# A change to a kernel

A Trainium2 kernel in raw Bass. Each change is traced through the code before it is run; then its result is given, and at the end why.

## The inputs

The reference program's inputs, by name, type and shape:

~~~text
x: float32 [32, 32, 256]
itok_B_0_7: int32 [32]
fside_8xS_0: float32 [8, 32]
L0_cond_weights: float32 [8, 32, 32]
L0_ffn_gate_w: float32 [256, 768]
L0_ffn_up_w: float32 [256, 768]
L0_ffn_down_w: float32 [768, 256]
L0_ffn_gate_scale: float32 [768]
L0_ffn_up_scale: float32 [768]
L0_ffn_down_scale: float32 [256]
~~~

## The kernel

This version passes the check below.

~~~python
from contextlib import ExitStack
import concourse.bass as bass
from concourse import mybir
ALU = mybir.AluOpType
ACT = mybir.ActivationFunctionType
BF16 = mybir.dt.bfloat16
F32 = mybir.dt.float32
F32R = mybir.dt.float32r
I32 = mybir.dt.int32
U32 = mybir.dt.uint32
P = 128
def adaln_ffn(
    nc: bass.Bass,
    x: bass.AP,
    subjects: bass.AP,
    consts: bass.AP,
    weights: bass.AP,
    down_scale: bass.AP,
    out: bass.AP,
):
    B, C, T = out.shape
    D = C
    N = 8
    J = P // C
    G = B // J
    KC = T // P
    IC = weights.shape[0]
    HALVES = 2
    TOK = B * D // HALVES
    GH = G // HALVES
    GU = 2 * KC * P
    WCOL = GU + T
    STEPS = IC * HALVES
    LAG = 2
    SLOTS = 4
    BITS = 3
    PAIRS = N // 2
    LAST = 2
    LO_ROW = 32
    WARM = (8, 2, 1, 1)
    STEP = [(i, n) for i in range(IC - 3) for n in range(HALVES)] + [(i, n) for n in range(HALVES)
                                                                     for i in range(IC - 3, IC)]
    HALF_DONE = [max(s for s, (_, m) in enumerate(STEP) if m == n) for n in range(HALVES)]
    assert TOK == 512 and B * C == G * P and weights.shape[2] == WCOL
    EXPONENT = 0x7F800000
    LEAST = 2.0 ** -6
    BELOW = 1.0 - 2.0 ** -15
    SHIFT = 2.0 ** (23 - 3)
    BIAS = N * D
    SCALES = BIAS + D
    CONSTS = SCALES + 2 * IC
    FLAT = G
    out_rows = out.rearrange("(g j) c t -> (j c) g t", j=J)
    with ExitStack() as ctx:
        def sb(name, shape, dt=F32):
            return ctx.enter_context(nc.sbuf_tensor(name, shape, dt))
        def ps(name, shape):
            return ctx.enter_context(nc.psum_tensor(name, shape, F32))
        def sem(name):
            return ctx.enter_context(nc.semaphore(name))
        x_sb = sb("x_sb", [P, G, T])
        subj_i = sb("subj_i", [P, G + B], I32)
        const_in = sb("const_in", [P, CONSTS])
        cond_rep = const_in[:, 0:BIAS].rearrange("p (q e d) -> p q e d", e=2, d=D)
        bias_in = const_in[:, BIAS:BIAS + D]
        scale_col = const_in[:, SCALES:CONSTS]
        down_sc = sb("down_sc", [P, T])
        w_in = sb("w_in", [P, IC, WCOL])
        w_big = sb("w_big", [P, IC, WCOL])
        w_q = sb("w_q", [P, IC, WCOL], F32R)
        bit_of = sb("bit_of", [P, BITS], I32)
        iota_p = sb("iota_p", [P, 1])
        big_least = sb("big_least", [P, 1])
        warm = sb("warm", [P, P], BF16)
        ones_f = sb("ones_f", [P, P])
        ones_r = sb("ones_r", [P, P], F32R)
        pick_b = sb("pick_b", [P, B])
        cond_bd = sb("cond_bd", [P, G, P])
        bits_sb = sb("bits_sb", [P, BITS - 1, G], I32)
        bias_r = sb("bias_r", [P, D], F32R)
        bias_tok = sb("bias_tok", [P, B, D], F32R)
        h_hi = sb("h_hi", [P, HALVES, KC, TOK], F32R)
        h_lo = sb("h_lo", [P, HALVES, KC, TOK], F32R)
        silu = sb("silu", [P, 2, TOK])
        fuse = sb("fuse", [P, SLOTS, TOK])
        f_hi = sb("f_hi", [P, SLOTS, TOK], F32R)
        f_lo = sb("f_lo", [P, SLOTS, TOK], F32R)
        y_sc = sb("y_sc", [P, G, T])
        res = sb("res", [P, G, T])
        acc = ps("acc", [P, 4, 512])
        gu = ps("gu", [P, 2, 2, 512])
        gu_flat = gu.rearrange("p s w c -> p (s w c)")
        warm_ps = gu[:, 0, 0]
        tree = [gu_flat[:, at:at + 512].rearrange("p (q g d) -> p q g d", g=GH, d=D) for at in (512 + 256, 3 * 512)]
        bits = [acc[:, 3, 0:G].bitcast(I32), bits_sb[:, 0], bits_sb[:, 1]]
        subj_in = sem("subj_in")
        const_ld = sem("const_ld")
        down_sc_ld = sem("down_sc_ld")
        x_ld = [sem(f"x_ld{n}") for n in range(HALVES)]
        w_ld = [sem(f"w_ld{i}") for i in range(IC)]
        w_down_ld = sem("w_down_ld")
        warm_set = sem("warm_set")
        iota_made = sem("iota_made")
        ones_set = sem("ones_set")
        least_set = sem("least_set")
        bit_set = sem("bit_set")
        bd_zeroed = sem("bd_zeroed")
        bits_made = sem("bits_made")
        bias_pick_made = sem("bias_pick_made")
        tree_even = [sem(f"tree_even{n}") for n in range(HALVES)]
        tree_level = [sem(f"tree_level{n}") for n in range(HALVES)]
        cond_placed = [sem(f"cond_placed{n}") for n in range(HALVES)]
        bias_hi_made = sem("bias_hi_made")
        bias_lo_made = sem("bias_lo_made")
        bias_placed = sem("bias_placed")
        ones_made = sem("ones_made")
        h_made = sem("h_made")
        h_hi_made = sem("h_hi_made")
        h_lo_made = sem("h_lo_made")
        quant_power = sem("quant_power")
        quant_big = sem("quant_big")
        sum_dve = sem("sum_dve")
        sum_pool = sem("sum_pool")
        quant_dve = sem("quant_dve")
        quant_pool = sem("quant_pool")
        gate_made = sem("gate_made")
        up_made = sem("up_made")
        silu_made = sem("silu_made")
        fuse_made = sem("fuse_made")
        f_hi_made = sem("f_hi_made")
        f_lo_made = sem("f_lo_made")
        down_made = sem("down_made")
        y_made = sem("y_made")
        y_scaled = sem("y_scaled")
        res_dve = sem("res_dve")
        res_pool = sem("res_pool")
        stored = sem("stored")
        block = ctx.enter_context(nc.Block())
        GATE = KC * P
        BIGS = ((0, 0, GU), (1, 0, WCOL), (0, GU, WCOL)) + tuple((i, 0, WCOL) for i in range(2, IC))
        DVE_PIECES = ((0, 0, GATE),) + tuple((i, 0, WCOL) for i in range(2, IC))
        POOL_PIECES = ((0, GATE, GU), (1, 0, GU), (0, GU, WCOL), (1, GU, WCOL))
        def big_count(i, lo):
            return 1 + [b for b, (t, l, h) in enumerate(BIGS) if t == i and l <= lo < h][0]
        def wait_quant(eng, i, lo):
            for pieces, done in ((DVE_PIECES, quant_dve), (POOL_PIECES, quant_pool)):
                for e, (t, l, h) in enumerate(pieces):
                    if t == i and l <= lo < h:
                        eng.wait_ge(done, e + 1)
        @block.sync
        def _(sp):
            def load_x(n):
                sp.dma_start(x_sb[:, n * GH:(n + 1) * GH], x[n]).then_inc(x_ld[n], 16)
            def load_w(i):
                sp.dma_start(w_in[:, i], weights[i]).then_inc(w_ld[i], 16)
            sp.dma_start(const_in[:], consts).then_inc(const_ld, 16)
            load_x(0)
            sp.dma_start(w_in[:, 0, 0:GU], weights[0, :, 0:GU]).then_inc(w_ld[0], 16)
            load_x(1)
            load_w(1)
            sp.dma_start(w_in[:, 0, GU:WCOL], weights[0, :, GU:WCOL]).then_inc(w_down_ld, 16)
            for i in range(2, IC):
                load_w(i)
            sp.dma_start(down_sc[:], down_scale.partition_broadcast(P)).then_inc(down_sc_ld, 16)
            def store(m0, m1):
                sp.dma_start(out_rows[:, m0:m1], res[:, m0:m1]).then_inc(stored, 16)
            sp.wait_ge(res_pool, 2)
            store(0, 2)
            sp.wait_ge(res_pool, 3)
            sp.wait_ge(res_dve, 1)
            store(2, 4)
            sp.wait_ge(res_pool, 4)
            sp.wait_ge(res_dve, 2)
            store(4, 6)
            sp.wait_ge(res_dve, 4)
            store(7, 8)
            sp.wait_ge(stored, 16 * 5)
        @block.scalar
        def _(act):
            act.dma_start(subj_i[:], subjects).then_inc(subj_in, 16)
            def big(b):
                i, lo, hi = BIGS[b]
                act.wait_ge(quant_power, b + 1)
                nc.scalar.activation(w_big[:, i, lo:hi], w_big[:, i, lo:hi], ACT.Relu, bias=big_least[:],
                                     scale=BELOW * SHIFT).then_inc(quant_big, 1)
            nc.scalar.preload_act_table(ACT.Silu)
            act.wait_ge(const_ld, 16)
            nc.scalar.copy(tree[0][:, 2:PAIRS], cond_rep[:, 2:PAIRS, 0].unsqueeze(2).to_broadcast([P, 2, GH, D])
                           ).then_inc(tree_even[0], 1)
            nc.scalar.copy(tree[1], cond_rep[:, :, 0].unsqueeze(2).to_broadcast([P, PAIRS, GH, D])
                           ).then_inc(tree_even[1], 1)
            def place(n):
                groups = slice(n * GH, (n + 1) * GH)
                act.wait_ge(tree_level[n], BITS)
                for j in range(0, 2):
                    rows = slice(j * C, (j + 1) * C)
                    nc.scalar.copy(cond_bd[rows, groups, j * D:(j + 1) * D],
                                   tree[n][rows, 0]).then_inc(cond_placed[n], 1)
            def high_of_h(n, k):
                act.wait_ge(h_made, KC * n + k + 1)
                nc.scalar.copy(h_hi[:, n, k], acc[:, KC * n + k]).then_inc(h_hi_made, 1)
            act.wait_ge(bd_zeroed, 1)
            act.wait_ge(least_set, 1)
            place(0)
            high_of_h(0, 0)
            place(1)
            high_of_h(0, 1)
            big(0)
            high_of_h(1, 0)
            big(1)
            high_of_h(1, 1)
            big(2)
            def silu_of(s):
                act.wait_ge(gate_made, s + 1)
                if s >= 2:
                    act.wait_ge(fuse_made, s - 1)
                i = STEP[s][0]
                nc.scalar.activation(silu[:, s % 2], gu[:, s % 2, 0], ACT.Silu,
                                     scale=scale_col[:, i:i + 1]).then_inc(silu_made, 1)
            def round_of(s, cols, count):
                act.wait_ge(fuse_made, count)
                if s >= SLOTS:
                    act.wait_ge(down_made, s - SLOTS + 1)
                nc.scalar.copy(f_hi[:, s % SLOTS, cols], fuse[:, s % SLOTS, cols]).then_inc(f_hi_made, 1)
            for s in range(STEPS):
                silu_of(s)
                if s < STEPS - 1:
                    round_of(s, slice(0, TOK), s + 1)
                if s < 2:
                    big(s + 3)
                elif s in (3, 4):
                    big(s + 2)
            for q in range(LAST):
                round_of(STEPS - 1, slice(q * TOK // LAST, (q + 1) * TOK // LAST), STEPS + q)
            act.wait_ge(res_dve, 3)
            act.dma_start(out_rows[:, 6:7], res[:, 6:7]).then_inc(stored, 16)
        @block.gpsimd
        def _(pool):
            nc.gpsimd.iota(iota_p[:], [[0, 1]], base=0, channel_multiplier=1,
                           allow_small_or_imprecise_dtypes=True).then_inc(iota_made, 1)
            pool.wait_ge(iota_made, 1)
            nc.gpsimd.iota(iota_p[LO_ROW:2 * LO_ROW], [[0, 1]], base=0, channel_multiplier=1,
                           allow_small_or_imprecise_dtypes=True).then_inc(iota_made, 1)
            pool.wait_ge(iota_made, 2)
            pool.wait_ge(const_ld, 16)
            nc.gpsimd.tensor_copy(bias_r[:], bias_in).then_inc(bias_hi_made, 1)
            pool.wait_ge(bias_hi_made, 1)
            nc.gpsimd.tensor_tensor(bias_r[LO_ROW:2 * LO_ROW], bias_in[LO_ROW:2 * LO_ROW],
                                    bias_r[LO_ROW:2 * LO_ROW].bitcast(F32), ALU.subtract).then_inc(bias_lo_made, 1)
            pool.wait_ge(bias_pick_made, 1)
            pool.wait_ge(bias_lo_made, 1)
            for n in range(HALVES):
                batches = slice(n * TOK // D, (n + 1) * TOK // D)
                shape = [P, TOK // D, D]
                nc.gpsimd.tensor_tensor(bias_tok[:, batches], pick_b[:, batches].unsqueeze(2).to_broadcast(shape),
                                        bias_r[:].bitcast(F32).unsqueeze(1).to_broadcast(shape),
                                        ALU.mult).then_inc(bias_placed, 1)
            for e, (i, lo, hi) in enumerate(POOL_PIECES):
                pool.wait_ge(quant_big, big_count(i, lo))
                nc.gpsimd.tensor_tensor(w_in[:, i, lo:hi], w_in[:, i, lo:hi], w_big[:, i, lo:hi],
                                        ALU.add).then_inc(sum_pool, 1)
                pool.wait_ge(sum_pool, e + 1)
                nc.gpsimd.tensor_tensor(w_q[:, i, lo:hi], w_in[:, i, lo:hi], w_big[:, i, lo:hi],
                                        ALU.subtract).then_inc(quant_pool, 1)
            for n in range(HALVES):
                pool.wait_ge(x_ld[n], 16)
            for m, scaled, lows in ((0, 1, 0), (1, 1, STEPS - 1), (2, 2, STEPS + LAST - 1), (4, 3, STEPS + LAST - 1)):
                pool.wait_ge(y_scaled, scaled)
                if lows:
                    pool.wait_ge(f_lo_made, lows)
                nc.gpsimd.tensor_tensor(res[:, m], y_sc[:, m], x_sb[:, m], ALU.add).then_inc(res_pool, 1)
        @block.vector
        def _(dve):
            def power(i, lo=0, hi=WCOL):
                dve.wait_ge(w_down_ld if i == 0 and lo == GU else w_ld[i], 16)
                nc.vector.tensor_scalar(w_big[:, i, lo:hi].bitcast(U32), w_in[:, i, lo:hi].bitcast(U32), EXPONENT,
                                        0, ALU.bitwise_and, ALU.bitwise_or).then_inc(quant_power, 1)
            def add_big(e):
                i, lo, hi = DVE_PIECES[e]
                dve.wait_ge(quant_big, big_count(i, lo))
                nc.vector.tensor_tensor(w_in[:, i, lo:hi], w_in[:, i, lo:hi], w_big[:, i, lo:hi],
                                        ALU.add).then_inc(sum_dve, 1)
            def take_big(e):
                i, lo, hi = DVE_PIECES[e]
                dve.wait_ge(sum_dve, e + 1)
                nc.vector.tensor_tensor(w_q[:, i, lo:hi], w_in[:, i, lo:hi], w_big[:, i, lo:hi],
                                        ALU.subtract).then_inc(quant_dve, 1)
            nc.vector.memset(warm[:].bitcast(U32), 0).then_inc(warm_set, 1)
            nc.vector.memset(ones_f[:], 1.0).then_inc(ones_set, 1)
            nc.vector.memset(big_least[:], LEAST * SHIFT).then_inc(least_set, 1)
            for k in range(BITS):
                nc.vector.memset(bit_of[:, k:k + 1], 1 << k).then_inc(bit_set, 1)
            nc.vector.memset(cond_bd[:], 0.0).then_inc(bd_zeroed, 1)
            dve.wait_ge(ones_set, 1)
            nc.vector.tensor_copy(ones_r[:], ones_f[:]).then_inc(ones_made, 1)
            dve.wait_ge(subj_in, 16)
            dve.wait_ge(bit_set, BITS)
            nc.vector.tensor_tensor(bits[0], subj_i[:, 0:G], bit_of[:, 0:1].to_broadcast([P, G]),
                                    ALU.bitwise_and).then_inc(bits_made, 1)
            nc.vector.tensor_tensor(bits_sb[:], subj_i[:, 0:G].unsqueeze(1).to_broadcast([P, BITS - 1, G]),
                                    bit_of[:, 1:BITS].unsqueeze(2).to_broadcast([P, BITS - 1, G]),
                                    ALU.bitwise_and).then_inc(bits_made, 1)
            dve.wait_ge(iota_made, 2)
            nc.vector.tensor_tensor(pick_b[:], subj_i[:, FLAT:FLAT + B], iota_p[:].to_broadcast([P, B]),
                                    ALU.is_equal).then_inc(bias_pick_made, 1)
            def select(n):
                groups = slice(n * GH, (n + 1) * GH)
                for k in range(BITS):
                    left = PAIRS >> k
                    if k == 0:
                        dve.wait_ge(tree_even[n], 2 - n)
                        to = tree[n]
                        data = cond_rep[:, :, 1].unsqueeze(2).to_broadcast([P, PAIRS, GH, D])
                    else:
                        dve.wait_ge(tree_level[n], k)
                        step = 1 << (k - 1)
                        to = tree[n][:, 0:PAIRS:2 * step]
                        data = tree[n][:, step:PAIRS:2 * step]
                    mask = bits[k][:, groups].unsqueeze(1).unsqueeze(3).to_broadcast([P, left, GH, D])
                    nc.vector.copy_predicated(to, mask, data).then_inc(tree_level[n], 1)
            def place(n):
                groups = slice(n * GH, (n + 1) * GH)
                dve.wait_ge(tree_level[n], BITS)
                for j in range(2, J):
                    rows = slice(j * C, (j + 1) * C)
                    nc.vector.tensor_copy(cond_bd[rows, groups, j * D:(j + 1) * D],
                                          tree[n][rows, 0]).then_inc(cond_placed[n], 1)
            dve.wait_ge(const_ld, 16)
            nc.vector.tensor_copy(tree[0][:, 0:2], cond_rep[:, 0:2, 0].unsqueeze(2).to_broadcast([P, 2, GH, D])
                                  ).then_inc(tree_even[0], 1)
            dve.wait_ge(bits_made, 2)
            select(0)
            dve.wait_ge(bd_zeroed, 1)
            place(0)
            select(1)
            place(1)
            power(0, 0, GU)
            def rest_of_h(n, k):
                dve.wait_ge(h_hi_made, KC * n + k + 1)
                nc.vector.tensor_tensor(h_lo[:, n, k], acc[:, KC * n + k], h_hi[:, n, k].bitcast(F32),
                                        ALU.subtract).then_inc(h_lo_made, 1)
            rest_of_h(0, 0)
            add_big(0)
            take_big(0)
            rest_of_h(0, 1)
            power(1)
            power(0, GU, WCOL)
            rest_of_h(1, 0)
            rest_of_h(1, 1)
            def fuse_of(s, cols):
                dve.wait_ge(up_made, s + 1)
                dve.wait_ge(silu_made, s + 1)
                if s >= SLOTS:
                    dve.wait_ge(f_lo_made, s - SLOTS + 1)
                i = STEP[s][0]
                nc.vector.scalar_tensor_tensor(
                    fuse[:, s % SLOTS, cols], gu[:, s % 2, 1, cols], scale_col[:, IC + i:IC + i + 1],
                    silu[:, s % 2, cols], ALU.mult, ALU.mult).then_inc(fuse_made, 1)
            def rest_of(s, cols, count):
                dve.wait_ge(f_hi_made, count)
                if s >= SLOTS:
                    dve.wait_ge(down_made, s - SLOTS + 1)
                nc.vector.tensor_tensor(f_lo[:, s % SLOTS, cols], fuse[:, s % SLOTS, cols],
                                        f_hi[:, s % SLOTS, cols].bitcast(F32),
                                        ALU.subtract).then_inc(f_lo_made, 1)
            whole = slice(0, TOK)
            def scale_y(m0, m1):
                col = (m0 % 2) * T
                nc.vector.tensor_tensor(y_sc[:, m0:m1],
                                        acc[:, m0 // 2, col:col + (m1 - m0) * T].rearrange("p (m t) -> p m t", t=T),
                                        down_sc[:].unsqueeze(1).to_broadcast([P, m1 - m0, T]),
                                        ALU.mult).then_inc(y_scaled, 1)
            def add_x(m, count):
                dve.wait_ge(y_scaled, count)
                nc.vector.tensor_tensor(res[:, m], y_sc[:, m], x_sb[:, m], ALU.add).then_inc(res_dve, 1)
            for s in range(STEPS - 1):
                fuse_of(s, whole)
                if s == 0:
                    power(2)
                elif s == 3:
                    power(4)
                elif s in (1, 2):
                    add_big(s)
                elif s in (4, 5):
                    add_big(s - 1)
                elif s == STEPS - 2:
                    dve.wait_ge(down_sc_ld, 16)
                    dve.wait_ge(down_made, HALF_DONE[0] + 1)
                    scale_y(0, 2)
                    scale_y(2, 4)
                rest_of(s, whole, s + 1)
                if s == 0:
                    power(3)
                elif s == 3:
                    power(5)
                elif s in (1, 2):
                    take_big(s)
                elif s in (4, 5):
                    take_big(s - 1)
            pieces = [slice(q * TOK // LAST, (q + 1) * TOK // LAST) for q in range(LAST)]
            for q in range(LAST):
                fuse_of(STEPS - 1, pieces[q])
            for q in range(LAST):
                rest_of(STEPS - 1, pieces[q], STEPS + q)
            for n in range(HALVES):
                dve.wait_ge(x_ld[n], 16)
            add_x(3, 2)
            dve.wait_ge(y_made, 2)
            scale_y(4, 6)
            dve.wait_ge(y_made, 4)
            scale_y(6, 8)
            add_x(5, 3)
            add_x(6, 4)
            add_x(7, 4)
        @block.tensor
        def _(pe):
            def keep_warm(count):
                for _ in range(count):
                    nc.tensor.matmul(warm_ps, warm[:], warm[:].unsqueeze(1).to_broadcast([P, TOK // P, P]), start=True, stop=True)
            pe.wait_ge(warm_set, 1)
            keep_warm(WARM[0])
            for k in range(BITS):
                pe.wait_ge(tree_level[0], k + 1)
                keep_warm(WARM[k + 1])
            for n in range(HALVES):
                pe.wait_ge(cond_placed[n], J)
                pe.wait_ge(x_ld[n], 16)
                for k in range(KC):
                    bank = acc[:, KC * n + k]
                    for g in range(GH):
                        nc.tensor.matmul(bank[:, g * P:(g + 1) * P], x_sb[:, n * GH + g, k * P:(k + 1) * P],
                                         cond_bd[:, n * GH + g], start=(g == 0), stop=False,
                                         skip_group_check=True)
                    if k == 0:
                        pe.wait_ge(ones_made, 1)
                        pe.wait_ge(bias_placed, n + 1)
                    nc.tensor.matmul(bank, ones_r[:], bias_tok[:, n * TOK // D:(n + 1) * TOK // D],
                                     start=False, stop=True, skip_group_check=True).then_inc(h_made, 1)
            GU_ORDER = (((0, 0), (1, 0), (0, 1), (1, 1)), ((0, 0), (0, 1), (1, 0), (1, 1)))
            def gate_up(s):
                i, n = STEP[s]
                if s >= 2:
                    pe.wait_ge(silu_made, s - 1)
                wait_quant(pe, i, 0)
                for v, part in GU_ORDER[s < 2]:
                    h, h_sem = ((h_hi, h_hi_made), (h_lo, h_lo_made))[v]
                    if part == 1 and v == 0 and i == 0:
                        wait_quant(pe, i, GATE)
                    if part == 1 and v == 0 and s >= 2:
                        pe.wait_ge(fuse_made, s - 1)
                    for k in range(KC):
                        if s < 2:
                            pe.wait_ge(h_sem, KC * n + k + 1)
                        col = (part * KC + k) * P
                        last = nc.tensor.matmul(gu[:, s % 2, part], w_q[:, i, col:col + P], h[:, n, k],
                                                start=(v == 0 and k == 0), stop=(v == 1 and k == KC - 1))
                    if v == 1:
                        last.then_inc((gate_made, up_made)[part], 1)
            def down_tile(s, v, m):
                i, n = STEP[s]
                tile = n * GH + m
                return nc.tensor.matmul(acc[:, tile // 2, (tile % 2) * T:(tile % 2 + 1) * T],
                                        (f_hi, f_lo)[v][:, s % SLOTS, m * P:(m + 1) * P], w_q[:, i, GU:WCOL],
                                        start=(i == 0 and v == 0 and tile % 2 == 0),
                                        stop=(i == IC - 1 and v == 1), skip_group_check=True)
            def down(s):
                i, n = STEP[s]
                wait_quant(pe, i, GU)
                pe.wait_ge(f_hi_made, s + 1)
                for m in range(GH):
                    down_tile(s, 0, m)
                pe.wait_ge(f_lo_made, s + 1)
                for m in range(GH):
                    last = down_tile(s, 1, m)
                last.then_inc(down_made, 1)
            for s in range(STEPS):
                gate_up(s)
                if s >= LAG:
                    down(s - LAG)
            def down_both(s, m):
                down_tile(s, 0, m)
                return down_tile(s, 1, m)
            def down_last(m):
                pe.wait_ge(f_lo_made, STEPS + m * LAST // GH)
                down_both(STEPS - 1, m).then_inc(y_made, 1)
            wait_quant(pe, STEP[STEPS - 2][0], GU)
            wait_quant(pe, STEP[STEPS - 1][0], GU)
            pe.wait_ge(f_lo_made, STEPS - 1)
            down_both(STEPS - 2, 0)
            down_both(STEPS - 2, 1)
            down_both(STEPS - 2, 2)
            down_last(0)
            down_last(1)
            down_both(STEPS - 2, 3)
            down_last(2)
            down_last(3)
def _layouts(inputs):
    import numpy as np
    x = np.asarray(inputs["x"])
    subjects = np.asarray(inputs["itok_B_0_7"]).reshape(-1)
    bias = np.asarray(inputs["fside_8xS_0"])
    cond = np.asarray(inputs["L0_cond_weights"])
    gate, up, down = (np.asarray(inputs[f"L0_ffn_{n}_w"]) for n in ("gate", "up", "down"))
    scales = [np.asarray(inputs[f"L0_ffn_{n}_scale"]) for n in ("gate", "up")]
    b, c, t = x.shape
    n, _, d = cond.shape
    j = P // c
    g = b // j
    kc, ic = t // P, gate.shape[1] // P
    halves = x.reshape(2, g // 2, j, c, t).transpose(0, 2, 3, 1, 4).reshape(2, P, g // 2, t)
    own = np.repeat(subjects.reshape(g, j).T, c, axis=0)
    subj = np.concatenate([own, np.tile(subjects[None], (P, 1))], axis=1)
    cond_rows = np.tile(cond.transpose(1, 0, 2).reshape(c, n * d), (j, 1))
    bias_rows = np.zeros((P, d), bias.dtype)
    bias_rows[0:n] = bias
    bias_rows[32:32 + n] = bias
    scale_cols = np.concatenate([s.reshape(ic, P).T for s in scales], axis=1)
    consts = np.concatenate([cond_rows, bias_rows, scale_cols], axis=1)
    parts = [w.reshape(kc, P, ic, P).transpose(2, 1, 0, 3).reshape(ic, P, kc * P) for w in (gate, up)]
    weights = np.concatenate([*parts, down.reshape(ic, P, t)], axis=2)
    return {"x": halves, "subjects": subj, "consts": consts, "weights": weights,
            "down_scale": np.asarray(inputs["L0_ffn_down_scale"])}
def kernel(**inputs):
    import numpy as _np
    import concourse.bacc as _bacc
    from concourse import mybir as _mybir
    from concourse.bass_utils import run_bass_kernel_spmd as _run
    nc = _bacc.Bacc("TRN2", target_bir_lowering=False, num_devices=1)
    arrays, args = {}, []
    for name, a in _layouts(inputs).items():
        a = _np.ascontiguousarray(a)
        arrays[f"in_{name}_dram"] = a
        args.append(nc.dram_tensor(f"in_{name}_dram", a.shape, _mybir.dt.from_np(a.dtype), kind="ExternalInput").ap())
    shape = _np.asarray(inputs["x"]).shape
    args.append(nc.dram_tensor("out_0_dram", shape, _mybir.dt.float32, kind="ExternalOutput").ap())
    adaln_ffn(nc, *args)
    r = _run(nc, [arrays], core_ids=[0])
    return r.results[0]["out_0_dram"]
~~~

## The check

Each version is built for the chip and then run in the instruction-level simulator with its race detector on. The run must end, and the outputs must be finite and agree with the reference within bounds. A version can fail by a data race, a semaphore race, a deadlock, NaN or inf, wrong values, a read of memory that it has not written, or a refusal by the build. The simulator fills memory that was never written with NaN and refuses most reads of bytes that still belong to an earlier tile.

## Change 1, to the kernel above

~~~diff
--- before.py
+++ after.py
@@ -15,11 +15,12 @@
     subjects: bass.AP,
     consts: bass.AP,
     weights: bass.AP,
-    down_scale: bass.AP,
+    x_by_time: bass.AP,
     out: bass.AP,
 ):
-    B, C, T = out.shape
-    D = C
+    _, _, GH, T = x.shape
+    C = D = 32
+    B = out.shape[1] // D
     N = 8
     J = P // C
     G = B // J
@@ -27,7 +28,7 @@
     IC = weights.shape[0]
     HALVES = 2
     TOK = B * D // HALVES
-    GH = G // HALVES
+    TB = T // P
     GU = 2 * KC * P
     WCOL = GU + T
     STEPS = IC * HALVES
@@ -38,8 +39,9 @@
     LAST = 2
     LO_ROW = 32
     WARM = (8, 2, 1, 1)
-    STEP = [(i, n) for i in range(IC - 3) for n in range(HALVES)] + [(i, n) for n in range(HALVES)
-                                                                     for i in range(IC - 3, IC)]
+    PIECES = [slice(q * TOK // LAST, (q + 1) * TOK // LAST) for q in range(LAST)]
+    STEP = [(i, n) for i in range(IC - 2) for n in range(HALVES)] + [(i, n) for n in range(HALVES)
+                                                                     for i in range(IC - 2, IC)]
     HALF_DONE = [max(s for s, (_, m) in enumerate(STEP) if m == n) for n in range(HALVES)]
     assert TOK == 512 and B * C == G * P and weights.shape[2] == WCOL
     EXPONENT = 0x7F800000
@@ -48,9 +50,9 @@
     SHIFT = 2.0 ** (23 - 3)
     BIAS = N * D
     SCALES = BIAS + D
-    CONSTS = SCALES + 2 * IC
+    CONSTS = SCALES + 2 * IC + TB
     FLAT = G
-    out_rows = out.rearrange("(g j) c t -> (j c) g t", j=J)
+    out_rows = out.rearrange("(b p) c -> p b c", p=P)
     with ExitStack() as ctx:
         def sb(name, shape, dt=F32):
             return ctx.enter_context(nc.sbuf_tensor(name, shape, dt))
@@ -63,8 +65,8 @@
         const_in = sb("const_in", [P, CONSTS])
         cond_rep = const_in[:, 0:BIAS].rearrange("p (q e d) -> p q e d", e=2, d=D)
         bias_in = const_in[:, BIAS:BIAS + D]
-        scale_col = const_in[:, SCALES:CONSTS]
-        down_sc = sb("down_sc", [P, T])
+        scale_col = const_in[:, SCALES:SCALES + 2 * IC]
+        down_col = const_in[:, SCALES + 2 * IC:CONSTS]
         w_in = sb("w_in", [P, IC, WCOL])
         w_big = sb("w_big", [P, IC, WCOL])
         w_q = sb("w_q", [P, IC, WCOL], F32R)
@@ -76,7 +78,8 @@
         ones_r = sb("ones_r", [P, P], F32R)
         pick_b = sb("pick_b", [P, B])
         cond_bd = sb("cond_bd", [P, G, P])
-        bits_sb = sb("bits_sb", [P, BITS - 1, G], I32)
+        tree_sb = sb("tree_sb", [P, TOK])
+        bits_sb = sb("bits_sb", [P, BITS, G], I32)
         bias_r = sb("bias_r", [P, D], F32R)
         bias_tok = sb("bias_tok", [P, B, D], F32R)
         h_hi = sb("h_hi", [P, HALVES, KC, TOK], F32R)
@@ -85,17 +88,18 @@
         fuse = sb("fuse", [P, SLOTS, TOK])
         f_hi = sb("f_hi", [P, SLOTS, TOK], F32R)
         f_lo = sb("f_lo", [P, SLOTS, TOK], F32R)
-        y_sc = sb("y_sc", [P, G, T])
-        res = sb("res", [P, G, T])
+        x_tok = sb("x_tok", [P, TB, HALVES, TOK])
+        y_sc = sb("y_sc", [P, TOK])
+        res = sb("res", [P, TB, HALVES, TOK])
         acc = ps("acc", [P, 4, 512])
         gu = ps("gu", [P, 2, 2, 512])
+        warm_ps = gu[:, 0, 0]
         gu_flat = gu.rearrange("p s w c -> p (s w c)")
-        warm_ps = gu[:, 0, 0]
-        tree = [gu_flat[:, at:at + 512].rearrange("p (q g d) -> p q g d", g=GH, d=D) for at in (512 + 256, 3 * 512)]
-        bits = [acc[:, 3, 0:G].bitcast(I32), bits_sb[:, 0], bits_sb[:, 1]]
+        tree = [t.rearrange("p (q g d) -> p q g d", g=GH, d=D) for t in (gu_flat[:, 512 + 256:1024 + 256], tree_sb)]
+        bits_ps = acc[:, 3, 0:BITS * G].bitcast(I32).rearrange("p (k g) -> p k g", g=G)
         subj_in = sem("subj_in")
         const_ld = sem("const_ld")
-        down_sc_ld = sem("down_sc_ld")
+        x_tok_ld = sem("x_tok_ld")
         x_ld = [sem(f"x_ld{n}") for n in range(HALVES)]
         w_ld = [sem(f"w_ld{i}") for i in range(IC)]
         w_down_ld = sem("w_down_ld")
@@ -136,10 +140,9 @@
         res_pool = sem("res_pool")
         stored = sem("stored")
         block = ctx.enter_context(nc.Block())
-        GATE = KC * P
         BIGS = ((0, 0, GU), (1, 0, WCOL), (0, GU, WCOL)) + tuple((i, 0, WCOL) for i in range(2, IC))
-        DVE_PIECES = ((0, 0, GATE),) + tuple((i, 0, WCOL) for i in range(2, IC))
-        POOL_PIECES = ((0, GATE, GU), (1, 0, GU), (0, GU, WCOL), (1, GU, WCOL))
+        DVE_PIECES = ((0, 0, GU), (0, GU, WCOL), (2, 0, WCOL), (1, GU, WCOL)) + tuple((i, 0, WCOL) for i in range(3, IC))
+        POOL_PIECES = ((1, 0, GU),)
         def big_count(i, lo):
             return 1 + [b for b, (t, l, h) in enumerate(BIGS) if t == i and l <= lo < h][0]
         def wait_quant(eng, i, lo):
@@ -161,19 +164,17 @@
             sp.dma_start(w_in[:, 0, GU:WCOL], weights[0, :, GU:WCOL]).then_inc(w_down_ld, 16)
             for i in range(2, IC):
                 load_w(i)
-            sp.dma_start(down_sc[:], down_scale.partition_broadcast(P)).then_inc(down_sc_ld, 16)
-            def store(m0, m1):
-                sp.dma_start(out_rows[:, m0:m1], res[:, m0:m1]).then_inc(stored, 16)
-            sp.wait_ge(res_pool, 2)
-            store(0, 2)
-            sp.wait_ge(res_pool, 3)
+            sp.dma_start(x_tok[:], x_by_time.rearrange("(b p) (n c) -> p b n c", p=P, n=HALVES)).then_inc(x_tok_ld, 16)
+            def store(b, lo, hi):
+                sp.dma_start(out_rows[:, b, lo:hi], res[:, b].rearrange("p n c -> p (n c)")[:, lo:hi]).then_inc(stored, 16)
             sp.wait_ge(res_dve, 1)
-            store(2, 4)
-            sp.wait_ge(res_pool, 4)
+            store(0, 0, TOK)
+            sp.wait_ge(res_pool, 1)
+            store(1, 0, TOK)
             sp.wait_ge(res_dve, 2)
-            store(4, 6)
+            store(0, TOK, 2 * TOK)
             sp.wait_ge(res_dve, 4)
-            store(7, 8)
+            store(1, TOK + TOK // 2, 2 * TOK)
             sp.wait_ge(stored, 16 * 5)
         @block.scalar
         def _(act):
@@ -203,37 +204,40 @@
             act.wait_ge(least_set, 1)
             place(0)
             high_of_h(0, 0)
-            place(1)
+            big(0)
             high_of_h(0, 1)
-            big(0)
+            big(1)
             high_of_h(1, 0)
-            big(1)
             high_of_h(1, 1)
-            big(2)
-            def silu_of(s):
-                act.wait_ge(gate_made, s + 1)
+            def silu_of(s, q=0, cols=slice(0, TOK)):
+                act.wait_ge(gate_made, s + q + 1)
                 if s >= 2:
                     act.wait_ge(fuse_made, s - 1)
                 i = STEP[s][0]
-                nc.scalar.activation(silu[:, s % 2], gu[:, s % 2, 0], ACT.Silu,
+                nc.scalar.activation(silu[:, s % 2, cols], gu[:, (s + q) % 2, 0, cols], ACT.Silu,
                                      scale=scale_col[:, i:i + 1]).then_inc(silu_made, 1)
-            def round_of(s, cols, count):
-                act.wait_ge(fuse_made, count)
+            def round_of(s, q=0, cols=slice(0, TOK)):
+                act.wait_ge(fuse_made, s + q + 1)
                 if s >= SLOTS:
                     act.wait_ge(down_made, s - SLOTS + 1)
                 nc.scalar.copy(f_hi[:, s % SLOTS, cols], fuse[:, s % SLOTS, cols]).then_inc(f_hi_made, 1)
-            for s in range(STEPS):
+            for s in range(STEPS - 1):
                 silu_of(s)
-                if s < STEPS - 1:
-                    round_of(s, slice(0, TOK), s + 1)
-                if s < 2:
-                    big(s + 3)
-                elif s in (3, 4):
+                if s == 0:
+                    big(2)
+                round_of(s)
+                if s in (1, 2):
                     big(s + 2)
+                elif s in (4, 5):
+                    big(s + 1)
+            act.wait_ge(down_made, HALF_DONE[0] + 1)
+            nc.scalar.activation(y_sc[:], acc[:, 1], ACT.Copy, scale=down_col[:, 1:2]).then_inc(y_scaled, 1)
             for q in range(LAST):
-                round_of(STEPS - 1, slice(q * TOK // LAST, (q + 1) * TOK // LAST), STEPS + q)
+                silu_of(STEPS - 1, q, PIECES[q])
+            for q in range(LAST):
+                round_of(STEPS - 1, q, PIECES[q])
             act.wait_ge(res_dve, 3)
-            act.dma_start(out_rows[:, 6:7], res[:, 6:7]).then_inc(stored, 16)
+            act.dma_start(out_rows[:, 1, TOK:TOK + TOK // 2], res[:, 1, 1, 0:TOK // 2]).then_inc(stored, 16)
         @block.gpsimd
         def _(pool):
             nc.gpsimd.iota(iota_p[:], [[0, 1]], base=0, channel_multiplier=1,
@@ -255,6 +259,14 @@
                 nc.gpsimd.tensor_tensor(bias_tok[:, batches], pick_b[:, batches].unsqueeze(2).to_broadcast(shape),
                                         bias_r[:].bitcast(F32).unsqueeze(1).to_broadcast(shape),
                                         ALU.mult).then_inc(bias_placed, 1)
+            pool.wait_ge(bd_zeroed, 1)
+            pool.wait_ge(bias_placed, HALVES)
+            pool.wait_ge(tree_level[1], BITS)
+            for j in range(J):
+                rows = slice(j * C, (j + 1) * C)
+                nc.gpsimd.tensor_copy(cond_bd[rows, GH:G, j * D:(j + 1) * D], tree[1][rows, 0]
+                                      ).then_inc(cond_placed[1], 1)
+            pool.wait_ge(cond_placed[1], J)
             for e, (i, lo, hi) in enumerate(POOL_PIECES):
                 pool.wait_ge(quant_big, big_count(i, lo))
                 nc.gpsimd.tensor_tensor(w_in[:, i, lo:hi], w_in[:, i, lo:hi], w_big[:, i, lo:hi],
@@ -262,13 +274,9 @@
                 pool.wait_ge(sum_pool, e + 1)
                 nc.gpsimd.tensor_tensor(w_q[:, i, lo:hi], w_in[:, i, lo:hi], w_big[:, i, lo:hi],
                                         ALU.subtract).then_inc(quant_pool, 1)
-            for n in range(HALVES):
-                pool.wait_ge(x_ld[n], 16)
-            for m, scaled, lows in ((0, 1, 0), (1, 1, STEPS - 1), (2, 2, STEPS + LAST - 1), (4, 3, STEPS + LAST - 1)):
-                pool.wait_ge(y_scaled, scaled)
-                if lows:
-                    pool.wait_ge(f_lo_made, lows)
-                nc.gpsimd.tensor_tensor(res[:, m], y_sc[:, m], x_sb[:, m], ALU.add).then_inc(res_pool, 1)
+            pool.wait_ge(x_tok_ld, 16)
+            pool.wait_ge(y_scaled, 1)
+            nc.gpsimd.tensor_tensor(res[:, 1, 0], y_sc[:], x_tok[:, 1, 0], ALU.add).then_inc(res_pool, 1)
         @block.vector
         def _(dve):
             def power(i, lo=0, hi=WCOL):
@@ -295,11 +303,10 @@
             nc.vector.tensor_copy(ones_r[:], ones_f[:]).then_inc(ones_made, 1)
             dve.wait_ge(subj_in, 16)
             dve.wait_ge(bit_set, BITS)
-            nc.vector.tensor_tensor(bits[0], subj_i[:, 0:G], bit_of[:, 0:1].to_broadcast([P, G]),
-                                    ALU.bitwise_and).then_inc(bits_made, 1)
-            nc.vector.tensor_tensor(bits_sb[:], subj_i[:, 0:G].unsqueeze(1).to_broadcast([P, BITS - 1, G]),
-                                    bit_of[:, 1:BITS].unsqueeze(2).to_broadcast([P, BITS - 1, G]),
-                                    ALU.bitwise_and).then_inc(bits_made, 1)
+            for bits in (bits_ps, bits_sb):
+                nc.vector.tensor_tensor(bits[:], subj_i[:, 0:G].unsqueeze(1).to_broadcast([P, BITS, G]),
+                                        bit_of[:].unsqueeze(2).to_broadcast([P, BITS, G]),
+                                        ALU.bitwise_and).then_inc(bits_made, 1)
             dve.wait_ge(iota_made, 2)
             nc.vector.tensor_tensor(pick_b[:], subj_i[:, FLAT:FLAT + B], iota_p[:].to_broadcast([P, B]),
                                     ALU.is_equal).then_inc(bias_pick_made, 1)
@@ -316,7 +323,7 @@
                         step = 1 << (k - 1)
                         to = tree[n][:, 0:PAIRS:2 * step]
                         data = tree[n][:, step:PAIRS:2 * step]
-                    mask = bits[k][:, groups].unsqueeze(1).unsqueeze(3).to_broadcast([P, left, GH, D])
+                    mask = (bits_sb if n == 0 and k > 0 else bits_ps)[:, k, groups].unsqueeze(1).unsqueeze(3).to_broadcast([P, left, GH, D])
                     nc.vector.copy_predicated(to, mask, data).then_inc(tree_level[n], 1)
             def place(n):
                 groups = slice(n * GH, (n + 1) * GH)
@@ -333,85 +340,83 @@
             dve.wait_ge(bd_zeroed, 1)
             place(0)
             select(1)
-            place(1)
-            power(0, 0, GU)
             def rest_of_h(n, k):
                 dve.wait_ge(h_hi_made, KC * n + k + 1)
                 nc.vector.tensor_tensor(h_lo[:, n, k], acc[:, KC * n + k], h_hi[:, n, k].bitcast(F32),
                                         ALU.subtract).then_inc(h_lo_made, 1)
+            power(0, 0, GU)
             rest_of_h(0, 0)
+            power(1)
             add_big(0)
             take_big(0)
             rest_of_h(0, 1)
-            power(1)
-            power(0, GU, WCOL)
             rest_of_h(1, 0)
             rest_of_h(1, 1)
-            def fuse_of(s, cols):
-                dve.wait_ge(up_made, s + 1)
-                dve.wait_ge(silu_made, s + 1)
+            power(0, GU, WCOL)
+            def fuse_of(s, q=0, cols=slice(0, TOK)):
+                dve.wait_ge(up_made, s + q + 1)
+                dve.wait_ge(silu_made, s + q + 1)
                 if s >= SLOTS:
                     dve.wait_ge(f_lo_made, s - SLOTS + 1)
                 i = STEP[s][0]
                 nc.vector.scalar_tensor_tensor(
-                    fuse[:, s % SLOTS, cols], gu[:, s % 2, 1, cols], scale_col[:, IC + i:IC + i + 1],
+                    fuse[:, s % SLOTS, cols], gu[:, (s + q) % 2, 1, cols], scale_col[:, IC + i:IC + i + 1],
                     silu[:, s % 2, cols], ALU.mult, ALU.mult).then_inc(fuse_made, 1)
-            def rest_of(s, cols, count):
-                dve.wait_ge(f_hi_made, count)
+            def rest_of(s, q=0, cols=slice(0, TOK)):
+                dve.wait_ge(f_hi_made, s + q + 1)
                 if s >= SLOTS:
                     dve.wait_ge(down_made, s - SLOTS + 1)
                 nc.vector.tensor_tensor(f_lo[:, s % SLOTS, cols], fuse[:, s % SLOTS, cols],
                                         f_hi[:, s % SLOTS, cols].bitcast(F32),
                                         ALU.subtract).then_inc(f_lo_made, 1)
-            whole = slice(0, TOK)
-            def scale_y(m0, m1):
-                col = (m0 % 2) * T
-                nc.vector.tensor_tensor(y_sc[:, m0:m1],
-                                        acc[:, m0 // 2, col:col + (m1 - m0) * T].rearrange("p (m t) -> p m t", t=T),
-                                        down_sc[:].unsqueeze(1).to_broadcast([P, m1 - m0, T]),
-                                        ALU.mult).then_inc(y_scaled, 1)
-            def add_x(m, count):
-                dve.wait_ge(y_scaled, count)
-                nc.vector.tensor_tensor(res[:, m], y_sc[:, m], x_sb[:, m], ALU.add).then_inc(res_dve, 1)
+            def finish(n, b, cols=slice(0, TOK)):
+                nc.vector.scalar_tensor_tensor(res[:, b, n, cols], acc[:, TB * n + b, cols], down_col[:, b:b + 1],
+                                               x_tok[:, b, n, cols], ALU.mult, ALU.add).then_inc(res_dve, 1)
             for s in range(STEPS - 1):
-                fuse_of(s, whole)
+                fuse_of(s)
                 if s == 0:
+                    add_big(1)
+                elif s == 1:
                     power(2)
+                elif s == 2:
+                    take_big(2)
                 elif s == 3:
+                    add_big(4)
+                elif s == 4:
                     power(4)
-                elif s in (1, 2):
-                    add_big(s)
-                elif s in (4, 5):
-                    add_big(s - 1)
-                elif s == STEPS - 2:
-                    dve.wait_ge(down_sc_ld, 16)
-                    dve.wait_ge(down_made, HALF_DONE[0] + 1)
-                    scale_y(0, 2)
-                    scale_y(2, 4)
-                rest_of(s, whole, s + 1)
+                elif s == 5:
+                    add_big(5)
+                elif s == 6:
+                    add_big(6)
+                rest_of(s)
                 if s == 0:
+                    take_big(1)
+                elif s == 1:
                     power(3)
+                    add_big(2)
+                elif s == 2:
+                    add_big(3)
+                    take_big(3)
                 elif s == 3:
+                    take_big(4)
+                elif s == 4:
                     power(5)
-                elif s in (1, 2):
-                    take_big(s)
-                elif s in (4, 5):
-                    take_big(s - 1)
-            pieces = [slice(q * TOK // LAST, (q + 1) * TOK // LAST) for q in range(LAST)]
+                elif s == 5:
+                    take_big(5)
+                elif s == 6:
+                    take_big(6)
+            dve.wait_ge(x_tok_ld, 16)
+            dve.wait_ge(down_made, HALF_DONE[0] + 1)
+            finish(0, 0)
             for q in range(LAST):
-                fuse_of(STEPS - 1, pieces[q])
+                fuse_of(STEPS - 1, q, PIECES[q])
             for q in range(LAST):
-                rest_of(STEPS - 1, pieces[q], STEPS + q)
-            for n in range(HALVES):
-                dve.wait_ge(x_ld[n], 16)
-            add_x(3, 2)
+                rest_of(STEPS - 1, q, PIECES[q])
+            dve.wait_ge(y_made, 1)
+            finish(1, 0)
             dve.wait_ge(y_made, 2)
-            scale_y(4, 6)
-            dve.wait_ge(y_made, 4)
-            scale_y(6, 8)
-            add_x(5, 3)
-            add_x(6, 4)
-            add_x(7, 4)
+            for cols in PIECES:
+                finish(1, 1, cols)
         @block.tensor
         def _(pe):
             def keep_warm(count):
@@ -437,63 +442,57 @@
                     nc.tensor.matmul(bank, ones_r[:], bias_tok[:, n * TOK // D:(n + 1) * TOK // D],
                                      start=False, stop=True, skip_group_check=True).then_inc(h_made, 1)
             GU_ORDER = (((0, 0), (1, 0), (0, 1), (1, 1)), ((0, 0), (0, 1), (1, 0), (1, 1)))
-            def gate_up(s):
+            def gate_up(s, q=0, cols=slice(0, TOK)):
                 i, n = STEP[s]
                 if s >= 2:
-                    pe.wait_ge(silu_made, s - 1)
+                    pe.wait_ge(silu_made, s + q - 1)
                 wait_quant(pe, i, 0)
                 for v, part in GU_ORDER[s < 2]:
                     h, h_sem = ((h_hi, h_hi_made), (h_lo, h_lo_made))[v]
-                    if part == 1 and v == 0 and i == 0:
-                        wait_quant(pe, i, GATE)
                     if part == 1 and v == 0 and s >= 2:
-                        pe.wait_ge(fuse_made, s - 1)
+                        pe.wait_ge(fuse_made, s + q - 1)
                     for k in range(KC):
                         if s < 2:
                             pe.wait_ge(h_sem, KC * n + k + 1)
                         col = (part * KC + k) * P
-                        last = nc.tensor.matmul(gu[:, s % 2, part], w_q[:, i, col:col + P], h[:, n, k],
-                                                start=(v == 0 and k == 0), stop=(v == 1 and k == KC - 1))
+                        last = nc.tensor.matmul(gu[:, (s + q) % 2, part, cols], w_q[:, i, col:col + P],
+                                                h[:, n, k, cols], start=(v == 0 and k == 0),
+                                                stop=(v == 1 and k == KC - 1))
                     if v == 1:
                         last.then_inc((gate_made, up_made)[part], 1)
-            def down_tile(s, v, m):
+            def down_block(s, v, b, cols=slice(0, TOK)):
                 i, n = STEP[s]
-                tile = n * GH + m
-                return nc.tensor.matmul(acc[:, tile // 2, (tile % 2) * T:(tile % 2 + 1) * T],
-                                        (f_hi, f_lo)[v][:, s % SLOTS, m * P:(m + 1) * P], w_q[:, i, GU:WCOL],
-                                        start=(i == 0 and v == 0 and tile % 2 == 0),
+                return nc.tensor.matmul(acc[:, TB * n + b, cols], w_q[:, i, GU + b * P:GU + (b + 1) * P],
+                                        (f_hi, f_lo)[v][:, s % SLOTS, cols], start=(i == 0 and v == 0),
                                         stop=(i == IC - 1 and v == 1), skip_group_check=True)
             def down(s):
-                i, n = STEP[s]
-                wait_quant(pe, i, GU)
-                pe.wait_ge(f_hi_made, s + 1)
-                for m in range(GH):
-                    down_tile(s, 0, m)
-                pe.wait_ge(f_lo_made, s + 1)
-                for m in range(GH):
-                    last = down_tile(s, 1, m)
+                wait_quant(pe, STEP[s][0], GU)
+                for v, part_made in enumerate((f_hi_made, f_lo_made)):
+                    pe.wait_ge(part_made, s + 1)
+                    for b in range(TB):
+                        last = down_block(s, v, b)
                 last.then_inc(down_made, 1)
-            for s in range(STEPS):
+            for s in range(STEPS - 1):
                 gate_up(s)
                 if s >= LAG:
                     down(s - LAG)
-            def down_both(s, m):
-                down_tile(s, 0, m)
-                return down_tile(s, 1, m)
-            def down_last(m):
-                pe.wait_ge(f_lo_made, STEPS + m * LAST // GH)
-                down_both(STEPS - 1, m).then_inc(y_made, 1)
-            wait_quant(pe, STEP[STEPS - 2][0], GU)
-            wait_quant(pe, STEP[STEPS - 1][0], GU)
-            pe.wait_ge(f_lo_made, STEPS - 1)
-            down_both(STEPS - 2, 0)
-            down_both(STEPS - 2, 1)
-            down_both(STEPS - 2, 2)
-            down_last(0)
-            down_last(1)
-            down_both(STEPS - 2, 3)
-            down_last(2)
-            down_last(3)
+            down(STEPS - 1 - LAG)
+            for q in range(LAST):
+                gate_up(STEPS - 1, q, PIECES[q])
+            down(STEPS - 2)
+            s = STEPS - 1
+            wait_quant(pe, STEP[s][0], GU)
+            for q in range(LAST - 1):
+                for v, part_made in enumerate((f_hi_made, f_lo_made)):
+                    pe.wait_ge(part_made, s + q + 1)
+                    for b in range(TB):
+                        down_block(s, v, b, PIECES[q])
+            pe.wait_ge(f_hi_made, STEPS + LAST - 1)
+            down_block(s, 0, 0, PIECES[LAST - 1])
+            pe.wait_ge(f_lo_made, STEPS + LAST - 1)
+            down_block(s, 1, 0, PIECES[LAST - 1]).then_inc(y_made, 1)
+            down_block(s, 0, 1, PIECES[LAST - 1])
+            down_block(s, 1, 1, PIECES[LAST - 1]).then_inc(y_made, 1)
 def _layouts(inputs):
     import numpy as np
     x = np.asarray(inputs["x"])
@@ -514,12 +513,13 @@
     bias_rows = np.zeros((P, d), bias.dtype)
     bias_rows[0:n] = bias
     bias_rows[32:32 + n] = bias
-    scale_cols = np.concatenate([s.reshape(ic, P).T for s in scales], axis=1)
+    scales.append(np.asarray(inputs["L0_ffn_down_scale"]))
+    scale_cols = np.concatenate([s.reshape(-1, P).T for s in scales], axis=1)
     consts = np.concatenate([cond_rows, bias_rows, scale_cols], axis=1)
     parts = [w.reshape(kc, P, ic, P).transpose(2, 1, 0, 3).reshape(ic, P, kc * P) for w in (gate, up)]
     weights = np.concatenate([*parts, down.reshape(ic, P, t)], axis=2)
     return {"x": halves, "subjects": subj, "consts": consts, "weights": weights,
-            "down_scale": np.asarray(inputs["L0_ffn_down_scale"])}
+            "x_by_time": x.reshape(b * c, t).T}
 def kernel(**inputs):
     import numpy as _np
     import concourse.bacc as _bacc
@@ -531,8 +531,8 @@
         a = _np.ascontiguousarray(a)
         arrays[f"in_{name}_dram"] = a
         args.append(nc.dram_tensor(f"in_{name}_dram", a.shape, _mybir.dt.from_np(a.dtype), kind="ExternalInput").ap())
-    shape = _np.asarray(inputs["x"]).shape
-    args.append(nc.dram_tensor("out_0_dram", shape, _mybir.dt.float32, kind="ExternalOutput").ap())
+    b, c, t = _np.asarray(inputs["x"]).shape
+    args.append(nc.dram_tensor("out_0_dram", (t, b * c), _mybir.dt.float32, kind="ExternalOutput").ap())
     adaln_ffn(nc, *args)
     r = _run(nc, [arrays], core_ids=[0])
-    return r.results[0]["out_0_dram"]
+    return _np.ascontiguousarray(r.results[0]["out_0_dram"].T).reshape(b, c, t)
~~~

### Trace

1. Hunks in order.
- Header: `down_scale` becomes `x_by_time`. GH and T come from `x.shape`, and B comes from `out.shape[1] // D`. `PIECES` is new, STEP's tail is `IC - 2`, and CONSTS grows by TB.
- Buffers: `down_sc` goes. `down_col`, `tree_sb` and `x_tok` arrive. `bits_sb` grows, `y_sc` and `res` are reshaped, and `tree[1]` moves to SBUF. `bits_ps` sits in acc bank 3.
- Piece tables: DVE gets seven pieces, Pool one.
- SP: loads x_tok and stores time-major.
- ACT: place(1) goes, the bigs move, a Copy makes y_sc, and silu of the last step is split.
- Pool: places half 1 and does one final add.
- DVE: new masks, a new quantise schedule, and `finish`.
- PE: the last gate_up is split, and the down matmul has its operands swapped.
- Host: layouts and a final transpose.

2. Sizes. TOK = 512 gives B = 32, J = 4, G = 8, GH = 4. The inputs give T = 256, KC = TB = 2, IC = 6, STEPS = 12, GU = 512, WCOL = 768. The assert holds (32·32 = 8·128). STEP is (0,0),(0,1),(1,0),(1,1),(2,0),(2,1),(3,0),(3,1),(4,0),(5,0),(4,1),(5,1), so HALF_DONE = [9, 11]. SBUF stays near 140 KiB, far below the limit. PSUM is still 8 banks. GATE, `whole` and `down_sc` have no remaining use.

3. Masks and trees. Does any `copy_predicated` take two PSUM inputs? The Trainium skill's PSUM page says the second such input reads as zeros.
- n=0, k=0: mask `bits_ps`, data `cond_rep` in SBUF.
- n=0, k>0: mask `bits_sb`, data tree[0] in PSUM.
- n=1: mask `bits_ps`, data in SBUF (`cond_rep` or `tree_sb`).

One each at most. `dve.wait_ge(bits_made, 2)` covers both writes. Both are 4-byte writes, legal in PSUM. tree_sb is filled by ACT with `tree_even[1]` at 1, and select(1) waits for 2 - 1 = 1.

4. Can PE overwrite bits_ps in bank 3 while select(1) reads it? Bank 3 is first written by h for n=1, k=1, after `pe.wait_ge(cond_placed[1], J)`. Those four increments come only from Pool, after `pool.wait_ge(tree_level[1], BITS)`, which is after DVE's last mask read. Ordered. While select(1) runs, PE and ACT use banks 0 and 1.

5. Pool placement. It reads tree_sb (SBUF) and writes cond_bd groups 4..7 after `bd_zeroed`. DVE and ACT write groups 0..3, giving cond_placed[0] = 2 + 2 = 4. Shapes are [32, 4, 32] on both sides. Each copy uses its own 32 partitions, so no Q7 core reads another's fresh output. tree[0] in gu banks is finished before gate_up, since PE waited for cond_placed[0].

6. Quantise order, prologue. quant_power: power(0,0,GU)=1, power(1)=2, power(0,GU,WCOL)=3, matching BIGS 0..2.
- DVE: power, rest_of_h(0,0), power(1), add_big(0), take_big(0), rest(0,1), rest(1,0), rest(1,1), power.
- ACT: high(0,0), big(0), high(0,1), big(1), high(1,0), high(1,1).

Is there a cycle? DVE's add_big(0) needs quant_big 1, from big(0), which needs quant_power 1, already issued. ACT's high(1,0) follows big(1), which needs quant_power 2, placed before add_big(0). No cycle.

7. Quantise order, loop.
- s=0: ACT silu, big(2), round. DVE fuse, add_big(1) (quant_big 3), rest, take_big(1).
- s=1: DVE fuse, power(2) (4), rest, power(3) (5), add_big(2) (quant_big 4). ACT's big(3) follows round(1) and needs power 4, met.
- s=2: take_big(2) with sum_dve 3, rest, add_big(3) (quant_big 2), take_big(3) with sum_dve 4. ACT big(4) needs power 5.
- s=3: add_big(4) (5), take_big(4).
- s=4: power(4), power(5); ACT big(5) needs 6.
- s=5: add_big(5) (6), take. ACT big(6) needs 7.
- s=6: add_big(6) (7), take.

quant_dve rises in piece order. PE's needs: gate_up(2) takes quant_pool 1; gate_up(4) quant_dve 3; down(2) quant_dve 4, available after rest(2), which depends on gate_up(2) only. gate_up(6) needs 5, gate_up(8) 6, gate_up(9) 7, all from DVE steps whose up results precede them on PE. No deadlock. In their adds and subtracts Pool and DVE touch disjoint columns of weight 1.

8. Swapped down matmul. lhsT is `w_q[:, i, GU + b*P:...]` [128,128], rhs is f [128,512], and the output is acc bank 2n+b: time on partitions, tokens on columns. start at i=0, v=0 covers the whole bank; later ones accumulate. Could down(0) overwrite h before it is read? gate_up(0) and gate_up(1) waited for h_lo_made up to 4, and the h_lo reads follow the ACT reads. Closed.

9. Split last step, s=11. q=0 uses slot 1 with silu_made ≥ 10 and fuse_made ≥ 10, so s=9 is consumed. q=1 uses slot 0 with ≥ 11, so s=10 is consumed. gate_made becomes 12 and 13. ACT's silu half 1 waits for fuse_made 10, and fuse(9) was that buffer's last reader. round waits for down_made 8, so f slot 3 (s=7) is free. PE waits for f_hi/f_lo 12, then 13. The loop's skipped down(9) and down(10) are issued explicitly, giving down_made 10 before gate_up(11) and 11 after it.

10. Does ACT's wait for down_made 10 block? PE's down(9) needs f_lo 10, from rest(9), all earlier on ACT and DVE. No. Then ACT reads bank 1 and DVE bank 0, while PE writes only gu and banks 2 and 3. finish(1,0) reads bank 2 after y_made 1, when PE has only bank 3 left. finish(1,1) waits for y_made 2. The TensorE page says matmuls complete in program order, so these counts are sound. No bank conflict.

11. Operand legality. `finish` has one PSUM tensor, one SBUF tensor and a [P,1] scalar. ACT.Copy with a [P,1] scale is an ordinary ACTIVATE operand; the ScalarE page puts copy in every table set. The builder's own check is not printed. down_col bytes come from const_in, waited by both engines.

12. Outputs. res_dve 1 = (b0,n0), 2 = (b0,n1), 3 and 4 = the halves of (b1,n1); res_pool 1 = (b1,n0). SP and ACT wait exactly these, and five stores make 80. The x_tok readers, DVE and Pool, both wait for x_tok_ld.

13. Values. Token order is batch·32 + d with batch = (n·4+g)·4 + j, matching `x.reshape(b*c, t).T`. `scales` reshaped (-1, P).T puts down scale [p, b] last, at SCALES + 12. The host transposes back. Argument order matches the dict.

14. Weighing: no fault found. The riskiest new access is bits_ps in bank 3 under select(1), closed by `pool.wait_ge(tree_level[1], BITS)` ahead of the placements that PE awaits. A small doubt remains over the builder's view of Copy with a column scale. The forecast is a pass.

Verdict before the run: it passes the check (chance of passing: 90 in 100).

### Result

The version passed the check. It also gave the right result on a Trainium2 chip.

## Why change 1 passed

A near version failed with a data race:

~~~text
RaceCondition: Serialization hazard (Pool instruction with Q7 core 2 reading SBUF partitions 32-47 then Pool instruction with Q7 core 0 reading SBUF partitions 32-47): the earlier instruction is Pool instruction #11 and engine Pool is only synchronized with Pool instructions through #9 when the current instruction issues; two Q7 cores both reading, or both writing, the same 16 SBUF partitions at the same time can corrupt data and hang the Pool engine (seen on trn2 hardware). Make the Pool engine wait for the earlier instruction's completion before it issues the current one.
Earlier instruction:
[cut]
~~~

From that version to this one:

~~~diff
--- before.py
+++ after.py
@@ -261,4 +261,5 @@
                                         ALU.mult).then_inc(bias_placed, 1)
             pool.wait_ge(bd_zeroed, 1)
+            pool.wait_ge(bias_placed, HALVES)
             pool.wait_ge(tree_level[1], BITS)
             for j in range(J):
~~~

The riskiest place is the new Pool placement loop. The two `bias_tok` multiplies run on all 128 partitions from start 0, so Q7 core 2 reads partitions 32-47. The copy with `j = 1` starts at partition 32, so core 0 reads 32-47. Consecutive Pool instructions do not hold the cores together (GPSIMD page). The rule that two cores must not both read the same 16 partitions at once is printed in the message.

`pool.wait_ge(bias_placed, HALVES)` keeps them apart: both multiplies have completed before any copy issues. The near version differs only by that line. Its message has core 2, then core 0, reading 32-47, with Pool synchronized only through #9 and the earlier instruction #11. The pair is likely the second multiply and the `j = 1` copy. The other waits there do not help: `bd_zeroed` and `tree_level[1]` are raised by DVE and say nothing of Pool's own multiplies.

On the far side of the loop, `pool.wait_ge(cond_placed[1], J)` separates the copies from the next start-0 add; removing that was not run. The four copies themselves read disjoint rows. Half 1 was earlier placed by ACT and DVE, so the old kernel had no such Pool loop.

The trace in hindsight. The outcome was reached without the main reason. Step 5 decided the Pool loop by fresh output alone ("no Q7 core reads another's fresh output"); that is true, but it did not set the copies against the preceding multiplies or quote the `bias_placed` wait. Step 14 named `bits_ps` as the riskiest access instead.

Step 4 is false in "While select(1) runs, PE and ACT use banks 0 and 1": ACT's `place(0)` reads `tree[0]` in `gu[:, 0, 1]`, and nothing orders it before select(1). Its closure of bank 3 still stands.

The counts in steps 6, 7, 9, 10 and 12 hold on recount. The run settles step 11's guess over the builder and Copy with a column scale.

To carry over. When a change adds Pool compute instructions on a partition range that does not start at 0, count the Q7 cores from each operand's start and check for a completion wait against neighbouring Pool instructions with another start, even when both only read.
